# A change to a kernel

A Trainium2 kernel in raw Bass. Each change is traced through the code before it is run; then its result is given, and at the end why.

## The kernel

This version passes the check below. Parts that the changes do not touch are left out, as marked.

~~~python
from contextlib import ExitStack
import numpy as np
import concourse.bass as bass
from concourse import mybir
from concourse.alu_op_type import AluOpType as ALU
ACT = mybir.ActivationFunctionType
AX = mybir.AxisListType
# ... lines 8 to 13 stand in the diff
GB = 4
G = B // GB
G_PAIRS = G // 2
W = GB * P
LN_EPS = 1e-5
def allocator(nc, ctx, tag):
# ... lines 20 to 24 left out
    def sb(name, shape, dt=F32):
        return ctx.enter_context(nc.sbuf_tensor(f"{tag}_{name}", shape, dt))
    def ps(name, shape, dt=F32):
        return ctx.enter_context(nc.psum_tensor(f"{tag}_{name}", shape, dt))
    def sem(name):
        held.append(nc.alloc_semaphore(f"{tag}_{name}"))
        return held[-1]
    return sb, ps, sem
class Norm:
    UNROLL = 8
    def __init__(self, sb, sem):
# ... lines 36 to 78 left out
        ins = nc.vector.tensor_scalar(out4[:, b, :], X[:, n, :], norm.mean[:, bass.ds(n, 1)], norm.rstd[:, bass.ds(n, 1)],
                                      ALU.subtract, ALU.mult)
# ... lines 81 to 83 left out
class Chain:
    def __init__(self, eng, sem, base=0, done=0):
        self.eng, self.sem, self.base, self.done = eng, sem, base, done
# ... lines 87 to 90 left out
def laplacian(nc, sh, w, S):
    with ExitStack() as ctx:
        sb, ps, sem = allocator(nc, ctx, "lap")
# ... lines 94 to 96 left out
        cols = sb("cols", [P, 6])
# ... lines 98 to 105 left out
        block = ctx.enter_context(nc.Block())
        @block.sync
        def _(sp):
            sp.dma_start(adj[:, :], w["adj"]).then_inc(loaded, 16)
        @block.gpsimd
        def _(pool):
            pool.memset(ones[:, :], 1.0).then_inc(ones_ok, 1)
        @block.tensor
        def _(pe):
            pe.wait_ge(loaded, 16)
            pe.wait_ge(ones_ok, 1)
            nc.tensor.matmul(p[:, 0:1], adj[:, :], ones[:, :], start=True, stop=True).then_inc(sums_mm, 1)
            for n in range(2):
                pe.wait_ge(steps, (12, 14)[n])
                nc.tensor.transpose(p[:, 0:P], work[:, :], sh.ident[:, :]).then_inc(turn_mm, 1)
        @block.scalar
        def _(act):
            act.wait_ge(steps, 7)
            nc.scalar.activation(root, degree, ACT.Sqrt).then_inc(root_ok, 1)
# ... lines 125 to 148 left out
def tridiagonal(nc, sh, S, G, tri):
    with ExitStack() as ctx:
        sb, ps, sem = allocator(nc, ctx, "tri")
        below = sb("below", [P, P])
        before = sb("before", [P, P])
        after = sb("after", [P, P])
# ... lines 155 to 192 left out
        block = ctx.enter_context(nc.Block())
        @block.gpsimd
        def _(pool):
            for m in (below, before, after, ones):
                pool.memset(m[:, :], 1.0).then_inc(masks, 1)
            pool.wait_ge(masks, 4)
            pool.affine_select(out=below[:, :], in_=below[:, :], compare_op=ALU.is_gt, fill=0.0, base=0,
                               pattern=[[-1, P]], channel_multiplier=1).then_inc(masks, 1)
            pool.affine_select(out=before[:, :], in_=before[:, :], compare_op=ALU.is_equal, fill=0.0, base=-1,
                               pattern=[[-1, P]], channel_multiplier=1).then_inc(masks, 1)
            pool.affine_select(out=after[:, :], in_=after[:, :], compare_op=ALU.is_equal, fill=0.0, base=1,
                               pattern=[[-1, P]], channel_multiplier=1).then_inc(masks, 1)
        @block.scalar
        def _(act):
            with act.Fori(0, P - 2) as k:
                act.wait_ge(norm_mm, k + 1)
                nc.scalar.activation(nrm[:, :], p_n[:, 0:1], ACT.Sqrt).then_inc(norm_ok, 1)
                act.wait_ge(v_mm, k + 1)
                nc.scalar.copy(v_row[:, :], p_v[:, 0:P]).then_inc(v_ok, 1)
# ... lines 212 to 227 left out
        def _(dve):
# ... lines 229 to 233 left out
            with dve.Fori(0, P - 2) as k:
# ... lines 235 to 238 left out
                nc.vector.tensor_scalar(sgn2[:, :], p_s[:, 1:2], 0.0, 2.0, ALU.is_ge, ALU.mult).then_inc(hs, 1)
# ... lines 240 to 287 left out
def eigenvalues(nc, sh, tri, scaled, lam):
    PARTS, ROUNDS, UNROLL = 64, 2, 8
    POINTS = PARTS - 1
# ... lines 291 to 293 left out
    with ExitStack() as ctx:
        sb, ps, sem = allocator(nc, ctx, "eval")
# ... lines 296 to 307 left out
        count = sb("count", [P, POINTS])
# ... lines 309 to 320 left out
        block = ctx.enter_context(nc.Block())
        @block.gpsimd
        def _(pool):
            exact = dict(allow_small_or_imprecise_dtypes=True)
            pool.iota(kk[:, :], pattern=[[1, POINTS]], base=1, channel_multiplier=0, **exact).then_inc(iota_ok, 1)
            pool.iota(kk_all[:, :], pattern=[[1, POINTS]], base=1, channel_multiplier=POINTS, **exact).then_inc(iota_ok, 1)
            pool.iota(j[:, :], pattern=[[0, 1]], base=0, channel_multiplier=1, **exact).then_inc(iota_ok, 1)
            pool.iota(j_row[:, :], pattern=[[1, P]], base=0, channel_multiplier=0, **exact).then_inc(iota_ok, 1)
            pool.memset(ones[:, :], 1.0).then_inc(iota_ok, 1)
        @block.tensor
        def _(pe):
            pe.wait_ge(iota_ok, 5)
            pe.wait_ge(found_ok, 1)
            nc.tensor.matmul(p_found[:, 0:1], found[:, :], ones[:, :], start=True, stop=True).then_inc(found_mm, 1)
# ... lines 335 to 398 left out
        sb, ps, sem = allocator(nc, ctx, "evec")
# ... lines 400 to 436 left out
        block = ctx.enter_context(nc.Block())
        @block.gpsimd
        def _(pool):
            pool.iota(rev[:, :], pattern=[[-1, P]], base=P, channel_multiplier=0,
                      allow_small_or_imprecise_dtypes=True).then_inc(iota_ok, 1)
            pool.partition_all_reduce(lmax[:, :], lam[:, :], P, bass.bass_isa.ReduceOp.absmax).then_inc(lam_max, 1)
        @block.scalar
        def _(act):
            act.wait_ge(sq_ok, 1)
            nc.scalar.activation(s2[:, :], s1[:, :], ACT.Sqrt).then_inc(root_ok, 1)
# ... lines 447 to 527 left out
def back_and_refine(nc, sh, S, G, Y, U, UT):
    NEAR = 4e-6
    with ExitStack() as ctx:
        sb, ps, sem = allocator(nc, ctx, "ref")
# ... lines 532 to 539 left out
        E = sb("E", [P, P])
        ones = sb("ones", [P, P])
        cols = sb("cols", [P, 3])
# ... lines 543 to 547 left out
        block = ctx.enter_context(nc.Block())
        @block.gpsimd
        def _(pool):
            pool.memset(ones[:, :], 1.0).then_inc(ones_ok, 1)
# ... lines 552 to 608 left out
def l0_gnn(nc, sh, w):
    X = sh.X
    with ExitStack() as ctx:
        sb, ps, sem = allocator(nc, ctx, "l0g")
        U = sb("U", [P, P])
        UT = sb("UT", [P, P])
        with ExitStack() as inner:
            sbi, _, _ = allocator(nc, inner, "eig")
# ... lines 617 to 630 left out
        b1 = sb("b1", [P, 1])
        b2 = sb("b2", [P, P])
# ... lines 633 to 650 left out
        block = ctx.enter_context(nc.Block())
        @block.sync
        def _(sp):
            sp.dma_start(w1[:, :], w["L0_gnn_W1"]).then_inc(loaded, 16)
            sp.dma_start(w2[:, :], w["L0_gnn_W2"]).then_inc(loaded, 16)
            sp.dma_start(b1[:, :], w["L0_gnn_b1"].rearrange("(p a) -> p a", a=1)).then_inc(loaded, 16)
            sp.dma_start(b2[:, :], w["L0_gnn_b2"].partition_broadcast(P)).then_inc(loaded, 16)
# ... lines 658 to 677 left out
        def _(act):
            norm_deviation(nc, act, norm, sh)
            act.wait_ge(loaded, 16 * 4)
            with act.Fori(0, G_PAIRS) as i:
                for s in range(2):
                    g = i * 2 + s
                    act.wait_ge(agg_mm, g + 1)
                    nc.scalar.copy(agg[:, s, :], p_a[:, s, :]).then_inc(agg_ok, 1)
                for s in range(2):
                    g = i * 2 + s
                    act.wait_ge(h_mm, g + 1)
                    nc.scalar.activation(h[:, s, :], p_h[:, s, :], ACT.Relu, bias=b1[:, :]).then_inc(h_ok, 1)
# ... lines 690 to 709 left out
def l1_gnn(nc, sh, w):
    H = w["L1_gnn_W1"].shape[0]
    C = H // P
    X = sh.X
    with ExitStack() as ctx:
        sb, ps, sem = allocator(nc, ctx, "l1g")
# ... lines 716 to 766 left out
        y_ok = sem("y_ok")
        y_mm = sem("y_mm")
        x_ok = sem("x_ok")
        block = ctx.enter_context(nc.Block())
        @block.sync
        def _(sp):
            sp.dma_start(adj[:, :], w["adj"]).then_inc(loaded, 16)
            sp.dma_start(w1n[:, :, :], w["L1_gnn_W1"].rearrange("(c p) d -> p c d", p=P)).then_inc(loaded, 16)
            sp.dma_start(w2n[:, :], w["L1_gnn_W2"]).then_inc(loaded, 16)
            for k, name in enumerate(("b1", "g1", "be1")):
                sp.dma_start(vec1[:, k, :], w["L1_gnn_" + name].rearrange("(c p) -> p c", p=P)).then_inc(loaded, 16)
            for k, name in enumerate(("b2", "g2", "be2")):
                sp.dma_start(vec2[:, k:k + 1], w["L1_gnn_" + name].rearrange("(p a) -> p a", a=1)).then_inc(loaded, 16)
        @block.gpsimd
        def _(pool):
            pool.memset(ones[:, :], 1.0).then_inc(ones_ok, 1)
# ... lines 783 to 892 left out
        def _(pe):
# ... lines 894 to 928 left out
            with pe.Fori(0, G // 2) as i:
                for s in range(2):
                    g = i * 2 + s
                    pe.wait_ge(y_ok, g + 1)
# ... lines 933 to 936 left out
                    ins.then_inc(y_mm, 1)
SLOPE = 0.2
def l2_gnn(nc, sh, w):
    HEADS, DH = w["L2_gnn_a"].shape
    E = w["L2_gnn_src"].shape[0]
# ... lines 942 to 945 left out
    X = sh.X
    assert T * E <= 512 and U * E <= 512 and T * BH <= 512
    with ExitStack() as ctx:
        sb, ps, sem = allocator(nc, ctx, "l2g")
# ... lines 950 to 996 left out
        p_y = ps("p_y", [P, 2, 512])
# ... lines 998 to 1019 left out
        y_mm = sem("y_mm")
        y_ok = sem("y_ok")
        o_mm = sem("o_mm")
        x_ok = sem("x_ok")
        block = ctx.enter_context(nc.Block())
        LOADS = 8
        @block.sync
        def _(sp):
            sp.dma_start(adj[:, :], w["adj"]).then_inc(loaded, 16)
            for k, name in enumerate(("W_lin", "W_val", "W_out")):
                sp.dma_start(wn[:, k, :], w["L2_gnn_" + name]).then_inc(loaded, 16)
            sp.dma_start(a_b[:, :], w["L2_gnn_a"].rearrange("h d -> (h d)").partition_broadcast(P)).then_inc(loaded, 16)
            sp.dma_start(ends_i[:, 0, :], w["L2_gnn_src"].rearrange("(t p) -> p t", p=P)).then_inc(loaded, 16)
            sp.dma_start(ends_i[:, 1, :], w["L2_gnn_dst"].rearrange("(t p) -> p t", p=P)).then_inc(loaded, 16)
            sp.dma_start(src_ri[:, :], w["L2_gnn_src"].partition_broadcast(P)).then_inc(loaded, 16)
        @block.gpsimd
        def _(pool):
            small = dict(allow_small_or_imprecise_dtypes=True)
            pool.iota(order[:, :], pattern=[[P, T]], base=0, channel_multiplier=1, **small).then_inc(iota_ok, 1)
            pool.iota(place_r[:, :], pattern=[[1, E]], base=0, channel_multiplier=0, **small).then_inc(iota_ok, 1)
            pool.iota(node[:, :], pattern=[[0, 1]], base=0, channel_multiplier=1, **small).then_inc(iota_ok, 1)
            pool.iota(node_r[:, :], pattern=[[1, P]], base=0, channel_multiplier=0, **small).then_inc(iota_ok, 1)
            pool.memset(tiny[:, :], 1e-8).then_inc(iota_ok, 1)
        @block.vector
        def _(dve):
# ... lines 1045 to 1085 left out
            nc.vector.scalar_tensor_tensor(out=last[:, :], in0=upto[:, :], scalar=-1.0, in1=order[:, :],
                                           op0=ALU.add, op1=ALU.is_equal).then_inc(pre, 1)
# ... lines 1088 to 1094 left out
            nc.vector.tensor_copy(wT[:, :, :], p_y[:, 1, 0:3 * P].rearrange("p (k n) -> p k n", k=3)).then_inc(pre, 1)
# ... lines 1096 to 1127 left out
            nc.vector.tensor_copy(top_e[:, :, :], p_y[:, 1, 0:T * BH].rearrange("p (t k) -> p t k", t=T)).then_inc(soft, 1)
# ... lines 1129 to 1154 left out
        def _(act):
# ... lines 1156 to 1158 left out
            with act.Fori(0, G // 2) as i:
                for s in range(2):
                    g = i * 2 + s
                    act.wait_ge(turn_mm, g + 1)
                    nc.scalar.copy(xt[:, s, :], p_y[:, s, :]).then_inc(xt_ok, 1)
# ... lines 1164 to 1175 left out
            with act.Fori(0, G // 2) as i:
                for s in range(2):
                    g = i * 2 + s
                    act.wait_ge(y_mm, g + 1)
                    nc.scalar.copy(yT[:, s, :], p_y[:, s, :]).then_inc(y_ok, 1)
        @block.tensor
        def _(pe):
# ... lines 1183 to 1248 left out
            with pe.Fori(0, G // 2) as i:
# ... lines 1250 to 1257 left out
                for s in range(2):
                    g = i * 2 + s
                    pe.wait_ge(av_ok, g + 1)
                    for b in range(GB):
                        for t in range(T):
                            ins = nc.tensor.matmul(p_y[:, s, bass.ts(b, P)], av[:, s, t, bass.ts(b, P)], src_e[:, t, :],
                                                   start=t == 0, stop=t == T - 1)
                    ins.then_inc(y_mm, 1)
                for s in range(2):
                    g = i * 2 + s
                    pe.wait_ge(y_ok, g + 1)
# ... lines 1269 to 1273 left out
def l2_scores(nc, sh, w):
    M, K = w["L2_ffn_att_src"].shape
# ... lines 1276 to 1286 stand in the diff
        sb, ps, sem = allocator(nc, ctx, "l2s")
        norm = Norm(sb, sem)
# ... lines 1289 to 1298 left out
        z_own = sb("z_own", [P, B, M])
        sums = sb("sums", [P, B, MSG])
# ... lines 1301 to 1311 stand in the diff
        g_dst = sb("g_dst", [P, 2, TB, DST])
        z = sb("z", [P, 2, TB, M])
        msg = sb("msg", [P, 2, TB, MSG])
        row1 = sb("row1", [P, 2, TB, P])
        graph1 = sb("graph1", [P, 2, TB, B])
        wide = sb("wide", [P, 2, B, MSG])
        p_t = ps("p_t", [P, 2, 512])
        p_h = ps("p_h", [P, 2, 512])
        p_sum = ps("p_sum", [P, 3, 512])
# ... lines 1321 to 1327 stand in the diff
        xt_ok = sem("xt_ok")
        h_mm = sem("h_mm")
        h_ok = sem("h_ok")
        own_seq = sem("own_seq")
# ... lines 1332 to 1341 stand in the diff
        rows_in = [sem("rows_in_0"), sem("rows_in_1")]
        z_seq = sem("z_seq")
# ... lines 1344 to 1346 left out
        tile_mm = sem("tile_mm")
        all_mm = sem("all_mm")
# ... lines 1349 to 1425 stand in the diff
            sp.dma_start(wg[:, :], w["L2_ffn_W_gat"]).then_inc(loaded, 16)
            sp.dma_start(att[:, 0, :], w["L2_ffn_att_src"].rearrange("m k -> (m k)").partition_broadcast(P)).then_inc(loaded, 16)
            sp.dma_start(att[:, 1, :], w["L2_ffn_att_dst"].rearrange("m k -> (m k)").partition_broadcast(P)).then_inc(loaded, 16)
            for k, name in enumerate(("b_gat", "ln_gamma", "ln_beta")):
                sp.dma_start(affine[:, k, :], w["L2_ffn_" + name].partition_broadcast(P)).then_inc(loaded, 16)
            sp.wait_ge(own_seq, 8)
            sp.dma_start(table_src.rearrange("(b n) f -> n b f", n=P), own[:, :, :]).then_inc(tables_ok, 16)
            sp.dma_start(table_dst.rearrange("(b n) f -> n b f", n=P), dst_row[:, :, :]).then_inc(tables_ok, 16)
            sp.wait_ge(tables_ok, 32)
        @block.gpsimd
        def _(pool):
            pool.iota(col_r[:, :], pattern=[[1, P]], base=0, channel_multiplier=0, **small).then_inc(iota_ok, 1)
            pool.wait_ge(own_seq, 3)
            pool.partition_all_reduce(bound[:, :], top[:, :], P, bass.bass_isa.ReduceOp.max).then_inc(top_ok, 1)
            pool.wait_ge(tables_ok, 32)
            turns = pool.value_load(pairs[0:1, 0:1], min_val=1, max_val=L // (2 * TB))
            def gather(j, s):
                pool.wait_ge(idx_ok, j + 1)
                pool.sem_inc(idx_seen, 1)
                for k in range(TB):
                    pool.indirect_dma_start(out=g_src[:, s, k, :], out_offset=None, in_=table_src,
                                            in_offset=bass.IndirectOffsetOnAxis(ap=idx[:, s, 0, k:k + 1], axis=0))\
# ... lines 1448 to 1456 left out
            for s in range(2):
                pool.wait_ge(rows_in[s], (turns + 1) * (2 * TB * 16))
                pool.sem_inc(idx_seen, 1)
        @block.vector
        def _(dve):
# ... lines 1462 to 1501 left out
            dve.wait_ge(own_exp, 1)
            nc.vector.tensor_tensor(feats.rearrange("p b (m k) -> p b m k", m=M), feats.rearrange("p b (m k) -> p b m k", m=M),
# ... lines 1504 to 1513 stand in the diff
                    dve.wait_ge(idx_ok, j + 1)
                    nc.vector.tensor_tensor(row1[:, s, :, :], col.broadcast_to([P, TB, P]),
                                            idx[:, s, 2, :].unsqueeze(2).broadcast_to([P, TB, P]), ALU.is_equal)
                elif part == 1:
                    nc.vector.tensor_tensor(graph1[:, s, :, :], col[:, :, 0:B].broadcast_to([P, TB, B]),
                                            idx[:, s, 3, :].unsqueeze(2).broadcast_to([P, TB, B]), ALU.is_equal)
                    dve.wait_ge(rows_in[s], fills * (2 * TB * 16))
                    nc.vector.tensor_tensor(z[:, s, :, :], g_src[:, s, :, F:MSG], g_dst[:, s, :, 0:M], ALU.add).then_inc(z_seq, 1)
                elif part == 2:
# ... lines 1523 to 1525 left out
                elif part == 3:
# ... lines 1527 to 1529 left out
                else:
                    dve.wait_ge(w_ok, j + 1)
                    nc.vector.tensor_tensor(msg[:, s, :, 0:F].rearrange("p t (m k) -> p t m k", m=M),
                                            g_src[:, s, :, 0:F].rearrange("p t (m k) -> p t m k", m=M),
                                            msg[:, s, :, F:MSG].unsqueeze(3).broadcast_to([P, TB, M, K]), ALU.mult).then_inc(msg_ok, 1)
            PARTS = {2: 0, 3: 1, 4: 2, 5: 3, 7: 4}
            def widen(j, s, fills_next):
                dve.wait_ge(msg_ok, j + 1)
                for k in range(TB):
                    dve.wait_ge(tile_mm, j * TB + k + 1)
# ... lines 1540 to 1549 left out
            turns = dve.value_load(pairs[0:1, 0:1], min_val=1, max_val=L // (2 * TB))
# ... lines 1551 to 1596 left out
            nc.vector.tensor_scalar(sh.scores[:, :, :], sh.scores[:, :, :], 1.0 / M, None, ALU.mult).then_inc(end_seq, 1)
            dve.wait_ge(end_seq, 16)
        @block.scalar
        def _(act):
# ... lines 1601 to 1614 left out
            turns = act.value_load(pairs[0:1, 0:1], min_val=1, max_val=L // (2 * TB))
            def weights(j, s):
# ... lines 1617 to 1625 left out
        def _(pe):
# ... lines 1627 to 1648 left out
            turns = pe.value_load(pairs[0:1, 0:1], min_val=1, max_val=L // (2 * TB))
            with pe.Fori(0, turns) as i:
                for s in range(2):
                    for t in range(TB):
                        pe.wait_ge(wide_ok, (i * 2 + s) * TB + t + 1)
# ... lines 1654 to 1667 left out
    X = sh.X
    with ExitStack() as ctx:
        sb, ps, sem = allocator(nc, ctx, "l3g")
# ... lines 1671 to 1705 left out
        block = ctx.enter_context(nc.Block())
        @block.sync
        def _(sp):
            sp.dma_start(adj[:, :], w["adj"]).then_inc(loaded, 16)
            sp.dma_start(w1[:, :], w["L3_gnn_W1"]).then_inc(loaded, 16)
            sp.dma_start(w2[:, :, :], w["L3_gnn_W2"].rearrange("(c p) n -> p c n", p=P)).then_inc(loaded, 16)
            sp.dma_start(w3[:, :, :], w["L3_gnn_W3"].rearrange("(c p) n -> p c n", p=P)).then_inc(loaded, 16)
# ... lines 1713 to 1798 left out
class Gate:
    def __init__(self, sb, sem, nb, E):
        self.nb, self.E = nb, E
# ... lines 1802 to 1813 left out
        self.seq = sem("gate_seq")
        self.gap_ok = sem("gate_gap_ok")
        self.ratio_ok = sem("gate_ratio_ok")
    def wide(self, v):
        return v.unsqueeze(2).broadcast_to([P, self.nb, self.E])
CHOOSE_STEPS = 4
def choose(nc, dve, gate, L, top, one, rev, base):
    nc.vector.tensor_reduce(top, L, AX.X, ALU.max).then_inc(gate.seq, 1)
    dve.wait_ge(gate.seq, base + 1)
    nc.vector.tensor_tensor(one, L, gate.wide(top), ALU.is_ge).then_inc(gate.seq, 1)
    dve.wait_ge(gate.seq, base + 2)
    nc.vector.tensor_tensor(gate.cand[:, :, :], one, rev, ALU.mult).then_inc(gate.seq, 1)
    dve.wait_ge(gate.seq, base + 3)
    nc.vector.tensor_reduce(gate.rank[:, :], gate.cand[:, :, :], AX.X, ALU.max).then_inc(gate.seq, 1)
    dve.wait_ge(gate.seq, base + 4)
    return nc.vector.tensor_tensor(one, gate.cand[:, :, :], gate.wide(gate.rank[:, :]), ALU.is_equal)
def gate_top2(nc, dve, gate, L, rev, w):
    one, two = gate.first[:, :, :], gate.second[:, :, :]
    c = CHOOSE_STEPS
    choose(nc, dve, gate, L, gate.m1[:, :], one, rev, 0).then_inc(gate.seq, 1)
    dve.wait_ge(gate.seq, c + 1)
    nc.vector.scalar_tensor_tensor(out=gate.rest[:, :, :], in0=one, scalar=-BIG, in1=L, op0=ALU.mult,
                                   op1=ALU.add).then_inc(gate.seq, 1)
    dve.wait_ge(gate.seq, c + 2)
    choose(nc, dve, gate, gate.rest[:, :, :], gate.m2[:, :], two, rev, c + 2).then_inc(gate.seq, 1)
    nc.vector.tensor_tensor(gate.gap[:, :], gate.m2[:, :], gate.m1[:, :], ALU.subtract).then_inc(gate.gap_ok, 1)
    dve.wait_ge(gate.ratio_ok, 1)
    nc.vector.tensor_scalar(gate.den[:, :], gate.ratio[:, :], 1.0, None, ALU.add).then_inc(gate.seq, 1)
    dve.wait_ge(gate.seq, 2 * c + 4)
    nc.vector.reciprocal(gate.w1[:, :], gate.den[:, :]).then_inc(gate.seq, 1)
    dve.wait_ge(gate.seq, 2 * c + 5)
    nc.vector.tensor_tensor(gate.w2[:, :], gate.w1[:, :], gate.ratio[:, :], ALU.mult)
    nc.vector.tensor_tensor(one, one, gate.wide(gate.w1[:, :]), ALU.mult).then_inc(gate.seq, 1)
    dve.wait_ge(gate.seq, 2 * c + 6)
    nc.vector.tensor_tensor(two, two, gate.wide(gate.w2[:, :]), ALU.mult).then_inc(gate.seq, 1)
    dve.wait_ge(gate.seq, 2 * c + 7)
# ... lines 1850 to 1853 left out
class Bias:
    def __init__(self, sb, ps, sem, E, p_turn, p_sum):
        self.E = E
        self.nb = P // E
        self.wide = sb("bias_wide", [P, self.nb, P])
        self.turned = sb("bias_turned", [P, B // self.nb, P])
        self.p_turn, self.p_sum = p_turn, p_sum
        self.loaded = sem("bias_loaded")
        self.blocked = sem("bias_blocked")
        self.turn_mm = sem("bias_turn_mm")
        self.turn_ok = sem("bias_turn_ok")
        self.sum_mm = sem("bias_sum_mm")
        self.sum_ok = sem("bias_sum_ok")
def bias_load(nc, sp, bias, b2):
    for r in range(bias.nb):
        sp.dma_start(bias.wide[r * bias.E:(r + 1) * bias.E, :, :],
                     b2.unsqueeze(1).broadcast_to([bias.E, bias.nb, P])).then_inc(bias.loaded, 16)
def bias_block(nc, pool, bias):
# ... lines 1872 to 1876 left out
    pool.affine_select(out=v, in_=v, compare_op=ALU.is_ge, fill=0.0, base=bias.E - 1,
                       pattern=[[bias.E, bias.nb], [0, P]], channel_multiplier=-1).then_inc(bias.blocked, 1)
def bias_tensor(nc, pe, bias, weights, ident):
    flat = weights.rearrange("p b e -> p (b e)")
    for k in range(B // bias.nb):
        ins = nc.tensor.transpose(bias.p_turn[:, bass.ts(k, P)], flat[:, bass.ts(k, P)], ident)
# ... lines 1883 to 1886 left out
    for k in range(B // bias.nb):
        for q in range(bias.nb // GB):
            if n >= 2:
                pe.wait_ge(bias.sum_ok, n - 1)
            nc.tensor.matmul(bias.p_sum[:, n % 2, :], bias.turned[:, k, :], bias.wide[:, bass.ts(q, GB), :],
                             start=True, stop=True).then_inc(bias.sum_mm, 1)
            n += 1
def bias_vector(nc, dve, bias, X):
    dve.wait_ge(bias.turn_mm, 1)
    K = B // bias.nb
    nc.vector.tensor_copy(bias.turned[:, :, :], bias.p_turn[:, 0:K * P].rearrange("p (k n) -> p k n", k=K)).then_inc(bias.turn_ok, 1)
    for n in range(G):
        dve.wait_ge(bias.sum_mm, n + 1)
# ... lines 1900 to 1906 stand in the diff
    X = sh.X
    with ExitStack() as ctx:
        sb, ps, sem = allocator(nc, ctx, tag)
# ... lines 1910 to 1920 left out
        weights = sb("weights", [P, B, E])
        p_h = ps("p_h", [P, 4, 512])
        p_y = ps("p_y", [P, 2, 512])
        p_t = ps("p_t", [P, 2, 512])
        bias = Bias(sb, ps, sem, E, p_t[:, 0, :], p_y)
# ... lines 1926 to 1937 left out
        gate_ok = sem("gate_ok")
        h_mm = sem("h_mm")
# ... lines 1940 to 1945 stand in the diff
            dev2 = sb("dev2", [P, B])
            ratio = sb("ratio", [P, B])
            var1 = sb("var1", [P, B])
        if scores is None:
            wr = sb("wr", [P, E])
            brb = sb("brb", [P, E])
        else:
            logits = scores
        loads = 3 + (2 if gains is not None else 0) + (2 if scores is None else 0)
        block = ctx.enter_context(nc.Block())
        @block.sync
        def _(sp):
            sp.dma_start(w1[:, :, :], W1.rearrange("e d h -> d e h")).then_inc(loaded, 16)
            sp.dma_start(w2[:, :, :, :].rearrange("p e c n -> p (e c) n"),
                         W2.rearrange("e (c p) n -> p (e c) n", p=P)).then_inc(loaded, 16)
            sp.dma_start(b1c[:, :, :].rearrange("p e c -> p (e c)"),
                         b1.rearrange("e (c p) -> p (e c)", p=P)).then_inc(loaded, 16)
            if gains is not None:
                sp.dma_start(gT[:, :], gains.rearrange("e d -> d e")).then_inc(loaded, 16)
                sp.dma_start(sT[:, :], shifts.rearrange("e d -> d e")).then_inc(loaded, 16)
            if scores is None:
                sp.dma_start(wr[:, :], Wr).then_inc(loaded, 16)
                sp.dma_start(brb[:, :], br.partition_broadcast(P)).then_inc(loaded, 16)
            bias_load(nc, sp, bias, b2)
        @block.gpsimd
        def _(pool):
# ... lines 1972 to 1977 stand in the diff
            norm_inverse(nc, dve, norm)
            dve.wait_ge(loaded, 16 * loads)
            if gains is not None:
# ... lines 1981 to 2001 left out
            if scores is None:
                dve.wait_ge(logit_ok, G)
                if gains is not None:
                    nc.vector.tensor_tensor(logits[:, :, :], logits[:, :, :], gate.wide(dev2[:, :]),
# ... lines 2006 to 2009 left out
                dve.wait_ge(logit_ok, G + (2 if gains is not None else 1))
            gate_top2(nc, dve, gate, logits[:, :, :], rev[:, :, :], weights[:, :, :]).then_inc(gate_ok, 1)
            bias_vector(nc, dve, bias, X)
# ... lines 2013 to 2028 stand in the diff
            if gains is not None:
                act.wait_ge(again_ok, 2)
                nc.scalar.activation(dev2[:, :], var1[:, :], ACT.Sqrt, bias=sh.eps[:, :]).then_inc(dev2_ok, 1)
            with act.Fori(0, G // 2) as i:
# ... lines 2033 to 2037 left out
                if scores is None:
                    for s in range(2):
                        g = i * 2 + s
                        act.wait_ge(logit_mm, g + 1)
                        nc.scalar.copy(logits[:, bass.ts(g, GB), :],
                                       p_y[:, s, 0:GB * E].rearrange("p (b e) -> p b e", b=GB)).then_inc(logit_ok, 1)
            gate_ratio(nc, act, gate)
            act.sem_inc(h_ok, H_BANKS)
            with act.Fori(0, G) as g:
                for e in range(E):
                    act.wait_ge(y_mm, g * E + e + 1)
                    for c in range(C):
                        k = (e * C + c) % H_BANKS
                        act.wait_ge(h_mm, g * E * C + e * C + c + 1)
                        nc.scalar.activation(h[:, e % H_BUFFERS, c, :], p_h[:, k, :], ACT.Gelu,
                                             bias=b1c[:, e, c:c + 1]).then_inc(h_ok, 1)
        @block.tensor
        def _(pe):
# ... lines 2056 to 2083 left out
            pe.sem_inc(y_mm, H_BUFFERS)
# ... lines 2085 to 2090 left out
            def rows(g, e):
                pe.wait_ge(h_ok, g * E * C + (e + 1) * C + H_BANKS)
                pe.wait_ge(y_ok, g * E + e + 1)
# ... lines 2094 to 2097 left out
                ins.then_inc(y_mm, 1)
# ... lines 2099 to 2108 left out
def gate_top1(nc, dve, gate, L, p_l, bg, rev, w, g):
    base = g * GATE1_STEPS
    one = gate.first[:, :, :]
    nc.vector.tensor_tensor(L, p_l, bg, ALU.add).then_inc(gate.seq, 1)
    dve.wait_ge(gate.seq, base + 1)
    choose(nc, dve, gate, L, gate.m1[:, :], one, rev, base + 1).then_inc(gate.seq, 1)
    nc.vector.tensor_tensor(gate.rest[:, :, :], L, gate.wide(gate.m1[:, :]), ALU.subtract).then_inc(gate.gap_ok, 1)
    dve.wait_ge(gate.ratio_ok, g + 1)
    nc.vector.tensor_reduce(gate.den[:, :], gate.second[:, :, :], AX.X, ALU.add).then_inc(gate.seq, 1)
    dve.wait_ge(gate.seq, base + 7)
    nc.vector.reciprocal(gate.w1[:, :], gate.den[:, :]).then_inc(gate.seq, 1)
    dve.wait_ge(gate.seq, base + 8)
    nc.vector.tensor_tensor(w, one, gate.wide(gate.w1[:, :]), ALU.mult).then_inc(gate.seq, 1)
    dve.wait_ge(gate.seq, base + 9)
# ... lines 2123 to 2125 left out
def l0_ffn(nc, sh, w):
    E, H, _ = w["L0_ffn_Wd"].shape
# ... lines 2128 to 2130 left out
    Y_BANKS, H_BUFFERS = 2, 2
    X = sh.X
    with ExitStack() as ctx:
        sb, ps, sem = allocator(nc, ctx, "l0f")
# ... lines 2135 to 2146 left out
        weights = sb("weights", [P, B, E])
# ... lines 2148 to 2151 left out
        p_y = ps("p_y", [P, Y_BANKS, 512])
        bias = Bias(sb, ps, sem, E, p_l, p_y)
# ... lines 2154 to 2161 left out
        y_mm = sem("y_mm")
        y_free = sem("y_free")
        sum_seq = sem("sum_seq")
        block = ctx.enter_context(nc.Block())
        @block.sync
        def _(sp):
            sp.dma_start(w1[:, :], w["L0_ffn_W1"]).then_inc(loaded, 16)
            sp.dma_start(wg[:, :, :], w["L0_ffn_Wg"].rearrange("(c p) e -> p c e", p=P)).then_inc(loaded, 16)
            sp.dma_start(b1c[:, :], w["L0_ffn_b1"].rearrange("(c p) -> p c", p=P)).then_inc(loaded, 16)
            sp.dma_start(bgb[:, :], w["L0_ffn_bg"].partition_broadcast(P)).then_inc(loaded, 16)
            for c in range(C):
                sp.dma_start(wd[:, c, :, :], w["L0_ffn_Wd"][:, c * P:(c + 1) * P, :].rearrange("e p n -> p e n"))\
                  .then_inc(loaded, 16)
            bias_load(nc, sp, bias, w["L0_ffn_bd"])
        @block.gpsimd
        def _(pool):
            pool.iota(rev[:, :, :], pattern=[[0, GB], [-1, E]], base=E, channel_multiplier=0,
                      allow_small_or_imprecise_dtypes=True).then_inc(rev_ok, 1)
            bias_block(nc, pool, bias)
        @block.vector
        def _(dve):
# ... lines 2183 to 2192 left out
            dve.sem_inc(y_free, Y_BANKS)
# ... lines 2194 to 2197 left out
            def gather(g, b):
                n = g * GB + b
                for half in range(2):
                    k = g * ROUNDS + 2 * b + half
                    dve.wait_ge(y_mm, k + 1 + H_BUFFERS * ROUNDS)
# ... lines 2203 to 2207 left out
                    dve.wait_ge(y_free, k + 1 + Y_BANKS)
# ... lines 2209 to 2227 left out
        def _(act):
            norm_deviation(nc, act, norm, sh)
            with act.Fori(0, G // 2) as i:
                for s in range(2):
                    g = i * 2 + s
                    act.wait_ge(turn_mm, g + 1)
                    nc.scalar.copy(xT[:, g, :], p_y[:, s, :]).then_inc(xT_ok, 1)
            def gelus(g, s):
                act.wait_ge(y_mm, (g + 1) * ROUNDS)
# ... lines 2237 to 2245 left out
        def _(pe):
# ... lines 2247 to 2257 left out
            pe.sem_inc(y_mm, H_BUFFERS * ROUNDS)
# ... lines 2259 to 2272 left out
            def rows(g, s, b):
                for half in range(2):
                    pe.wait_ge(y_free, g * ROUNDS + 2 * b + half + 1)
                    for c in range(C):
                        ins = nc.tensor.matmul(p_y[:, half, :], h[:, s, c, bass.ts(b, P)],
                                               wd[:, c, half * HALF:(half + 1) * HALF, :], start=c == 0, stop=c == C - 1)
                    ins.then_inc(y_mm, 1)
# ... lines 2280 to 2293 left out
            group(G - 1, 1, True)
            pe.wait_ge(sum_seq, 2 * ROUNDS * G)
# ... lines 2296 to 2302 stand in the diff
STAGES = {"L0_gnn": l0_gnn, "L0_ffn": l0_ffn, "L1_gnn": l1_gnn, "L1_ffn": l1_ffn, "L2_gnn": l2_gnn, "L2_ffn": l2_ffn, "L3_gnn": l3_gnn, "L3_ffn": l3_ffn}
class Shared:
    pass
def program(nc, w, out, stages=None):
    with ExitStack() as ctx:
        def sb(name, shape):
            return ctx.enter_context(nc.sbuf_tensor(f"all_{name}", shape, F32))
        sh = Shared()
        sh.X = sb("X", [P, B, P])
        sh.ident = sb("ident", [P, P])
# ... lines 2313 to 2332 stand in the diff
        def _(pool):
            pool.memset(sh.eps[:, :], LN_EPS)
            pool.memset(sh.zeros[:, :], 0.0)
            pool.memset(sh.ident[:, :], 0.0).then_inc(zeroed, 1)
            pool.wait_ge(zeroed, 1)
            pool.affine_select(out=sh.ident[:, :], in_=sh.ident[:, :], compare_op=ALU.not_equal, fill=1.0, base=0,
                               pattern=[[-1, P]], channel_multiplier=1).then_inc(made, 1)
            pool.wait_ge(made, 1)
def end(nc, sh, out):
    with ExitStack() as ctx:
        sb, ps, sem = allocator(nc, ctx, "end")
        x_out = sem("x_out")
        block = ctx.enter_context(nc.Block())
        @block.sync
        def _(sp):
            sp.dma_start(out.rearrange("b n d -> n b d"), sh.X[:, :, :]).then_inc(x_out, 16)
            sp.wait_ge(x_out, 16)
INPUTS = ['x', 'adj', 'L0_gnn_W1', 'L0_gnn_b1', 'L0_gnn_W2', 'L0_gnn_b2', 'L0_ffn_W1', 'L0_ffn_b1', 'L0_ffn_Wg',
          'L0_ffn_bg', 'L0_ffn_Wd', 'L0_ffn_bd', 'L1_gnn_W1', 'L1_gnn_b1', 'L1_gnn_g1', 'L1_gnn_be1', 'L1_gnn_W2',
          'L1_gnn_b2', 'L1_gnn_g2', 'L1_gnn_be2', 'L1_ffn_Wr', 'L1_ffn_br', 'L1_ffn_ln_g', 'L1_ffn_ln_b', 'L1_ffn_W1',
# ... lines 2353 to 2369 left out
~~~

## The check

Each version is built for the chip and then run in the instruction-level simulator with its race detector on. The run must end, and the outputs must be finite and agree with the reference within bounds. A version can fail by a data race, a semaphore race, a deadlock, NaN or inf, wrong values, a read of memory that it has not written, or a refusal by the build. The simulator fills memory that was never written with NaN and refuses most reads of bytes that still belong to an earlier tile.

## Change 1, to the kernel above

~~~diff
--- before.py
+++ after.py
@@ -8,6 +8,7 @@
 F32 = mybir.dt.float32
 BF16 = mybir.dt.bfloat16
 I32 = mybir.dt.int32
+I16 = mybir.dt.int16
 U32 = mybir.dt.uint32
 P = 128
 B = 64
@@ -1276,11 +1277,9 @@
     F = M * K
     MSG = F + M
     DST = 2 * M
-    EDGES = w["L2_ffn_edge_index"].shape[1]
-    L = EDGES // P
-    NODES = B * P
+    L = list_length(w)
     SHIFT = P.bit_length() - 1
-    TB = 8
+    pairs = sh.pairs
     BANKS = [(0, 24), (24, 24), (48, 16)]
     X = sh.X
     with ExitStack() as ctx:
@@ -1301,11 +1300,6 @@
         mean = sb("mean", [P, B])
         var = sb("var", [P, B])
         dev = sb("dev", [P, B])
-        src = sb("src", [P, L + 2 * TB], I32)
-        dst = sb("dst", [P, L + 2 * TB], I32)
-        count = sb("count", [P, 1])
-        longest = sb("longest", [P, 1])
-        pairs = sb("pairs", [P, 1], I32)
         col_r = sb("col_r", [P, P])
         idx = sb("idx", [P, 2, 4, TB], I32)
         g_src = sb("g_src", [P, 2, TB, MSG])
@@ -1321,7 +1315,6 @@
         table_src = nc.dram_tensor("table_src", (NODES, MSG), F32, kind="Internal").ap()
         table_dst = nc.dram_tensor("table_dst", (NODES, DST), F32, kind="Internal").ap()
         loaded = sem("loaded")
-        edges_in = sem("edges_in")
         iota_ok = sem("iota_ok")
         xn_ok = sem("xn_ok")
         turn_mm = sem("turn_mm")
@@ -1332,10 +1325,6 @@
         top_ok = sem("top_ok")
         tables_ok = sem("tables_ok")
         own_exp = sem("own_exp")
-        list_seq = sem("list_seq")
-        moved = sem("moved")
-        longest_ok = sem("longest_ok")
-        pairs_ok = sem("pairs_ok")
         idx_seq = sem("idx_seq")
         idx_ok = sem("idx_ok")
         idx_seen = sem("idx_seen")
@@ -1349,77 +1338,6 @@
         end_seq = sem("end_seq")
         dev_ok = sem("dev_ok")
         small = dict(allow_small_or_imprecise_dtypes=True)
-        with ExitStack() as inner:
-            def sbi(name, shape, dt=F32):
-                return inner.enter_context(nc.sbuf_tensor(f"l2s_{name}", shape, dt))
-            away = sbi("away", [P, 2, L])
-            step = sbi("step", [P, L], I32)
-            dist = sbi("dist", [P, 2, L], I32)
-            block = inner.enter_context(nc.Block())
-            @block.sync
-            def _(sp):
-                e = w["L2_ffn_edge_index"].rearrange("k (p t) -> k p t", p=P)
-                sp.dma_start(src[:, 0:L], e[0]).then_inc(edges_in, 16)
-                sp.dma_start(dst[:, 0:L], e[1]).then_inc(edges_in, 16)
-            @block.gpsimd
-            def _(pool):
-                pool.wait_ge(list_seq, 3)
-                pool.partition_all_reduce(longest[:, :], count[:, :], P, bass.bass_isa.ReduceOp.max).then_inc(longest_ok, 1)
-            @block.vector
-            def _(dve):
-                dve.wait_ge(edges_in, 32)
-                nc.vector.tensor_scalar(src[:, 0:L], src[:, 0:L], NODES - 1, None, ALU.min)
-                nc.vector.tensor_scalar(away[:, 0, :], dst[:, 0:L], NODES, None, ALU.is_ge).then_inc(list_seq, 1)
-                dve.wait_ge(list_seq, 1)
-                nc.vector.tensor_tensor_scan(away[:, 1, :], away[:, 0, :], away[:, 0, :], 0.0, ALU.add,
-                                             ALU.bypass).then_inc(list_seq, 1)
-                dve.wait_ge(list_seq, 2)
-                nc.vector.tensor_scalar(count[:, :], away[:, 1, L - 1:L], -1.0, float(L), ALU.mult, ALU.add).then_inc(list_seq, 1)
-                nc.vector.tensor_scalar(away[:, 0, :], away[:, 0, :], -1.0, 1.0, ALU.mult, ALU.add).then_inc(list_seq, 1)
-                dve.wait_ge(list_seq, 4)
-                nc.vector.tensor_tensor(dist[:, 0, :], away[:, 0, :], away[:, 1, :], ALU.mult).then_inc(list_seq, 1)
-                n = 5
-                dve.wait_ge(list_seq, n)
-                bit, now = 1, 0
-                while bit < L:
-                    nc.vector.tensor_scalar(step[:, :], dist[:, now, :], bit, None, ALU.bitwise_and).then_inc(list_seq, 1)
-                    n += 1
-                    dve.wait_ge(list_seq, n)
-                    nc.vector.scalar_tensor_tensor(out=dist[:, 1 - now, :], in0=step[:, :], scalar=0, in1=dist[:, now, :],
-                                                   op0=ALU.is_equal, op1=ALU.mult).then_inc(list_seq, 1)
-                    n += 1
-                    dve.wait_ge(list_seq, n)
-                    nc.vector.copy_predicated(dist[:, 1 - now, 0:L - bit], step[:, bit:L], dist[:, now, bit:L])
-                    nc.vector.copy_predicated(src[:, 0:L - bit], step[:, bit:L], src[:, bit:L])
-                    nc.vector.copy_predicated(dst[:, 0:L - bit], step[:, bit:L], dst[:, bit:L]).then_inc(list_seq, 1)
-                    n += 1
-                    dve.wait_ge(list_seq, n)
-                    bit, now = 2 * bit, 1 - now
-                nc.vector.memset(src[:, L:L + 2 * TB], 0)
-                nc.vector.memset(dst[:, L:L + 2 * TB], NODES)
-                nc.vector.tensor_scalar(away[:, 0, :], away[:, 1, :], 0.0, None, ALU.mult).then_inc(list_seq, 1)
-                n += 1
-                dve.wait_ge(list_seq, n)
-                nc.vector.tensor_scalar(away[:, 0, :], away[:, 0, :], 1.0, None, ALU.add).then_inc(list_seq, 1)
-                n += 1
-                dve.wait_ge(list_seq, n)
-                nc.vector.tensor_tensor_scan(away[:, 1, :], away[:, 0, :], away[:, 0, :], 0.0, ALU.add,
-                                             ALU.bypass).then_inc(list_seq, 1)
-                n += 1
-                dve.wait_ge(list_seq, n)
-                nc.vector.tensor_scalar(away[:, 0, :], away[:, 1, :], count[:, 0:1], float(NODES), ALU.is_gt,
-                                        ALU.mult).then_inc(list_seq, 1)
-                n += 1
-                dve.wait_ge(list_seq, n)
-                nc.vector.tensor_tensor(dst[:, 0:L], dst[:, 0:L], away[:, 0, :], ALU.max).then_inc(list_seq, 1)
-                n += 1
-                dve.wait_ge(longest_ok, 1)
-                nc.vector.tensor_scalar(pairs[:, :], longest[:, :], 1.0, float(2 * TB - 1), ALU.max, ALU.add).then_inc(list_seq, 1)
-                n += 1
-                dve.wait_ge(list_seq, n)
-                nc.vector.tensor_scalar(pairs[:, :], pairs[:, :], (2 * TB).bit_length() - 1, None,
-                                        ALU.arith_shift_right).then_inc(pairs_ok, 1)
-                dve.wait_ge(pairs_ok, 1)
         block = ctx.enter_context(nc.Block())
         @block.sync
         def _(sp):
@@ -1504,10 +1422,13 @@
                                     head(own[:, :, F:MSG]), ALU.mult).then_inc(own_seq, 1)
             def indices(j, s):
                 cols = bass.ds(j * TB, TB)
-                nc.vector.tensor_copy(idx[:, s, 0, :], src[:, cols])
-                nc.vector.tensor_scalar(idx[:, s, 2, :], dst[:, cols], P - 1, None, ALU.bitwise_and)
-                nc.vector.tensor_scalar(idx[:, s, 3, :], dst[:, cols], SHIFT, None, ALU.arith_shift_right)
-                nc.vector.tensor_scalar(idx[:, s, 1, :], dst[:, cols], NODES - 1, None, ALU.min).then_inc(idx_ok, 1)
+                word = sh.edges[:, cols]
+                nc.vector.tensor_scalar(idx[:, s, 0, :], word, SRC_MASK, None, ALU.bitwise_and)
+                nc.vector.tensor_scalar(idx[:, s, 3, :], word, 16 + SHIFT, None, ALU.arith_shift_right)
+                nc.vector.tensor_scalar(idx[:, s, 1, :], word, 16, None, ALU.arith_shift_right).then_inc(idx_seq, 1)
+                dve.wait_ge(idx_seq, j + 1)
+                nc.vector.tensor_scalar(idx[:, s, 2, :], idx[:, s, 1, :], P - 1, None, ALU.bitwise_and)
+                nc.vector.tensor_scalar(idx[:, s, 1, :], idx[:, s, 1, :], NODES - 1, None, ALU.min).then_inc(idx_ok, 1)
             def message(j, s, fills, part):
                 col = col_r[:, :].unsqueeze(1)
                 if part == 0:
@@ -1900,7 +1821,87 @@
         xg = X[:, bass.ts(n, GB), :]
         nc.vector.tensor_tensor(xg, xg, bias.p_sum[:, n % 2, :].rearrange("p (b d) -> p b d", b=GB),
                                 ALU.add).then_inc(bias.sum_ok, 1)
-def experts_top2(nc, sh, w, tag, W1, b1, W2, b2, Wr=None, br=None, gains=None, shifts=None, scores=None):
+TB = 8
+NODES = B * P
+SRC_MASK = 2 ** 16 - 1
+def list_length(w):
+    return w["L2_ffn_edge_index"].shape[1] // P
+def edge_ends(sh):
+    return sh.edges[:, :].bitcast(I16).rearrange("p (t k) -> p t k", k=2)
+class Lists:
+    def __init__(self, sb, sem, sh, L):
+        self.sh, self.L = sh, L
+        self.step = sb("list_step", [P, L], I16)
+        self.dist = sb("list_dist", [P, 2, L], I16)
+        self.count = sb("list_count", [P, 1])
+        self.longest = sb("list_longest", [P, 1])
+        self.seq = sem("list_seq")
+        self.longest_ok = sem("longest_ok")
+        self.STEPS = (L - 1).bit_length()
+        self.TURNS = 2 + (self.STEPS + 1) // 2
+    def lengths(self, nc, pool):
+        pool.wait_ge(self.seq, 3)
+        pool.partition_all_reduce(self.longest[:, :], self.count[:, :], P, bass.bass_isa.ReduceOp.max)\
+            .then_inc(self.longest_ok, 1)
+    def part(self, nc, dve, turn, e):
+        L, step, dist, edges = self.L, self.step, self.dist, self.sh.edges
+        dst = edge_ends(self.sh)[:, :, 1]
+        if turn == 0:
+            self.begin(nc, dve, e, step, dist, dst[:, 0:L])
+        elif turn < self.TURNS - 1:
+            k = 2 * (turn - 1) + e // 3
+            if e >= 6 or k >= self.STEPS:
+                return
+            bit, now, base = 1 << k, k % 2, 5 + 3 * k
+            dve.wait_ge(self.seq, base + e % 3)
+            if e % 3 == 0:
+                nc.vector.tensor_scalar(step[:, :], dist[:, now, :], bit, None, ALU.bitwise_and).then_inc(self.seq, 1)
+            elif e % 3 == 1:
+                nc.vector.scalar_tensor_tensor(out=dist[:, 1 - now, :], in0=step[:, :], scalar=0, in1=dist[:, now, :],
+                                               op0=ALU.is_equal, op1=ALU.mult).then_inc(self.seq, 1)
+                nc.vector.copy_predicated(edges[:, 0:L - bit], step[:, bit:L], edges[:, bit:L])
+            else:
+                nc.vector.copy_predicated(dist[:, 1 - now, 0:L - bit], step[:, bit:L], dist[:, now, bit:L]).then_inc(self.seq, 1)
+        else:
+            self.end(nc, dve, e, step, dist, dst)
+    def begin(self, nc, dve, e, step, dist, dst):
+        L = self.L
+        if e == 0:
+            nc.vector.tensor_scalar(step[:, :], dst, float(NODES), None, ALU.is_ge).then_inc(self.seq, 1)
+        elif e == 1:
+            dve.wait_ge(self.seq, 1)
+            nc.vector.tensor_tensor_scan(dist[:, 1, :], step[:, :], step[:, :], 0.0, ALU.add, ALU.bypass).then_inc(self.seq, 1)
+        elif e == 2:
+            dve.wait_ge(self.seq, 2)
+            nc.vector.tensor_scalar(self.count[:, :], dist[:, 1, L - 1:L], -1.0, float(L), ALU.mult, ALU.add).then_inc(self.seq, 1)
+            nc.vector.tensor_scalar(step[:, :], step[:, :], -1.0, 1.0, ALU.mult, ALU.add).then_inc(self.seq, 1)
+        elif e == 3:
+            dve.wait_ge(self.seq, 4)
+            nc.vector.tensor_tensor(dist[:, 0, :], step[:, :], dist[:, 1, :], ALU.mult).then_inc(self.seq, 1)
+    def end(self, nc, dve, e, step, dist, dst):
+        L, base = self.L, 5 + 3 * self.STEPS
+        if e < 6:
+            dve.wait_ge(self.seq, base + e)
+        if e == 0:
+            nc.vector.memset(step[:, :], 1).then_inc(self.seq, 1)
+        elif e == 1:
+            nc.vector.tensor_tensor_scan(dist[:, 0, :], step[:, :], step[:, :], 0.0, ALU.add, ALU.bypass).then_inc(self.seq, 1)
+        elif e == 2:
+            nc.vector.tensor_scalar(step[:, :], dist[:, 0, :], self.count[:, 0:1], float(NODES), ALU.is_gt,
+                                    ALU.mult).then_inc(self.seq, 1)
+        elif e == 3:
+            nc.vector.memset(edge_ends(self.sh)[:, L:L + 2 * TB, 0], 0)
+            nc.vector.memset(dst[:, L:L + 2 * TB], NODES)
+            nc.vector.tensor_tensor(dst[:, 0:L], dst[:, 0:L], step[:, :], ALU.max).then_inc(self.seq, 1)
+        elif e == 4:
+            dve.wait_ge(self.longest_ok, 1)
+            nc.vector.tensor_scalar(self.sh.pairs[:, :], self.longest[:, :], 1.0, float(2 * TB - 1), ALU.max,
+                                    ALU.add).then_inc(self.seq, 1)
+        elif e == 5:
+            nc.vector.tensor_scalar(self.sh.pairs[:, :], self.sh.pairs[:, :], (2 * TB).bit_length() - 1, None,
+                                    ALU.arith_shift_right).then_inc(self.seq, 1)
+            dve.wait_ge(self.seq, base + 6)
+def experts_top2(nc, sh, w, tag, W1, b1, W2, b2, Wr=None, br=None, gains=None, shifts=None, scores=None, shorten=False):
     E, _, H = W1.shape
     H_BANKS, Y_BANKS, H_BUFFERS = 4, 2, 2
     C = H // P
@@ -1940,6 +1941,7 @@
         h_ok = sem("h_ok")
         y_mm = sem("y_mm")
         y_ok = sem("y_ok")
+        lists = Lists(sb, sem, sh, list_length(w)) if shorten else None
         if gains is not None:
             gT = sb("gT", [P, E])
             sT = sb("sT", [P, E])
@@ -1972,6 +1974,8 @@
             pool.iota(rev[:, :, :], pattern=[[0, B], [-1, E]], base=E, channel_multiplier=0,
                       allow_small_or_imprecise_dtypes=True).then_inc(rev_ok, 1)
             bias_block(nc, pool, bias)
+            if shorten:
+                lists.lengths(nc, pool)
         @block.vector
         def _(dve):
             norm_statistics(nc, dve, norm, X)
@@ -2013,16 +2017,23 @@
             dve.wait_ge(bias.sum_ok, G)
             dve.wait_ge(gate_ok, 1)
             dve.sem_inc(y_ok, Y_BANKS)
-            with dve.Fori(0, G) as g:
+            def take(g, e):
+                dve.wait_ge(y_mm, g * E + e + 1 + H_BUFFERS)
+                for c in range(GB):
+                    n = g * GB + c
+                    ins = nc.vector.scalar_tensor_tensor(out=X[:, n, :], in0=p_y[:, e % Y_BANKS, bass.ts(c, P)],
+                                                         scalar=weights[:, n, e:e + 1], in1=X[:, n, :],
+                                                         op0=ALU.mult, op1=ALU.add)
+                ins.then_inc(y_ok, 1)
+                dve.wait_ge(y_ok, g * E + e + 1 + Y_BANKS)
+            turns = lists.TURNS if shorten else 0
+            for g in range(turns):
                 for e in range(E):
-                    dve.wait_ge(y_mm, g * E + e + 1 + H_BUFFERS)
-                    for c in range(GB):
-                        n = g * GB + c
-                        ins = nc.vector.scalar_tensor_tensor(out=X[:, n, :], in0=p_y[:, e % Y_BANKS, bass.ts(c, P)],
-                                                             scalar=weights[:, n, e:e + 1], in1=X[:, n, :],
-                                                             op0=ALU.mult, op1=ALU.add)
-                    ins.then_inc(y_ok, 1)
-                    dve.wait_ge(y_ok, g * E + e + 1 + Y_BANKS)
+                    take(g, e)
+                    lists.part(nc, dve, g, e)
+            with dve.Fori(turns, G) as g:
+                for e in range(E):
+                    take(g, e)
         @block.scalar
         def _(act):
             norm_deviation(nc, act, norm, sh)
@@ -2296,7 +2307,7 @@
             bias_tensor(nc, pe, bias, weights, sh.ident[:, :])
 def l1_ffn(nc, sh, w):
     experts_top2(nc, sh, w, "l1f", w["L1_ffn_W1"], w["L1_ffn_b1"], w["L1_ffn_W2"], w["L1_ffn_b2"],
-                 Wr=w["L1_ffn_Wr"], br=w["L1_ffn_br"], gains=w["L1_ffn_ln_g"], shifts=w["L1_ffn_ln_b"])
+                 Wr=w["L1_ffn_Wr"], br=w["L1_ffn_br"], gains=w["L1_ffn_ln_g"], shifts=w["L1_ffn_ln_b"], shorten=True)
 def l3_ffn(nc, sh, w):
     experts_top2(nc, sh, w, "l3f", w["L3_ffn_W1"], w["L3_ffn_b1"], w["L3_ffn_W2"], w["L3_ffn_b2"],
                  Wr=w["L3_ffn_Wg"], br=w["L3_ffn_bg"])
@@ -2313,20 +2324,36 @@
         sh.eps = sb("eps", [P, 1])
         sh.zeros = sb("zeros", [P, P])
         sh.scores = sb("scores", [P, B, w["L2_ffn_W1"].shape[0]])
+        sh.edges = ctx.enter_context(nc.sbuf_tensor("all_edges", [P, list_length(w) + 2 * TB], I32))
+        sh.pairs = ctx.enter_context(nc.sbuf_tensor("all_pairs", [P, 1], I32))
         ctx.enter_context(nc.allow_non_contiguous_dma(reason="small vectors"))
         begin(nc, sh, w)
         for name in stages or STAGES:
             STAGES[name](nc, sh, w)
         end(nc, sh, out)
 def begin(nc, sh, w):
+    L = list_length(w)
     with ExitStack() as ctx:
         sb, ps, sem = allocator(nc, ctx, "begin")
+        wide = sb("wide", [P, 2, L], I32)
         x_in = sem("x_in")
+        edges_in = sem("edges_in")
+        packed = sem("packed")
         zeroed = sem("zeroed")
         made = sem("made")
         block = ctx.enter_context(nc.Block())
+        @block.vector
+        def _(dve):
+            edges = edge_ends(sh)
+            for k, most in enumerate((NODES - 1, NODES)):
+                dve.wait_ge(edges_in, (k + 1) * 16)
+                nc.vector.tensor_scalar(edges[:, 0:L, k], wide[:, k, :], float(most), None, ALU.min).then_inc(packed, 1)
+            dve.wait_ge(packed, 2)
         @block.sync
         def _(sp):
+            e = w["L2_ffn_edge_index"].rearrange("k (p t) -> k p t", p=P)
+            sp.dma_start(wide[:, 0, :], e[0]).then_inc(edges_in, 16)
+            sp.dma_start(wide[:, 1, :], e[1]).then_inc(edges_in, 16)
             sp.dma_start(sh.X[:, :, :], w["x"].rearrange("b n d -> n b d")).then_inc(x_in, 16)
             sp.wait_ge(x_in, 16)
         @block.gpsimd
~~~

### Trace

1. Hunks in order.
   - `I16` added.
   - `l2_scores`: takes `L` and `pairs` from outside; drops `src`, `dst`, `count`, `longest`, `pairs`, `edges_in`, `list_seq`, `moved`, `longest_ok`, `pairs_ok` and the whole inner block.
   - `indices`: unpacks `sh.edges`, with `idx_seq` between two groups.
   - New globals `TB`, `NODES`, `SRC_MASK`, and class `Lists` (`list_step`, `list_dist`, `list_count`, `list_longest`, `list_seq`, `longest_ok`).
   - `experts_top2`: `shorten`, Pool `lengths`, DVE `take` plus `part`, first `TURNS` groups unrolled.
   - `l1_ffn`: sets `shorten=True`.
   - `program`: `all_edges`, `all_pairs`.
   - `begin`: `wide`, `edges_in`, `packed`, a vector block, two more loads on SP.

2. Packing range. `NODES` is 64 * 128 = 8192. The low half holds at most 8191 and the high half at most 8192, and both fit int16. As an int32 word the largest is 8192 * 65536 + 8191, positive. `SRC_MASK` recovers the low half, a shift by 16 gives dst, and a shift by 16 + 7 = 23 gives dst // 128. The padding word has low 0 and high 8192, so idx 0 is 0, idx 3 is 64, idx 1 is min(8192, 8191) = 8191, idx 2 is 0. That equals the old values. Bitwise and shift forms work on raw bits, so words past 2^24 stay exact.

3. `indices` order. The three first instructions read `word`, and the third increments `idx_seq`. Trip j = 0 waits for 1, a middle trip j = 5 waits for 6. DVE is a strict FIFO and this is its own count, so the read of `idx[:, s, 1, :]` sees landed data. The `and` reads idx 1, then the in-place `min` rewrites it. Was `idx_seq` already incremented elsewhere? It was allocated before, and no printed line uses it; the rest is left out. Slot reuse waits sit partly in left-out lines.

4. Removed block. Its waits were `edges_in` 32, the `list_seq` chain, `longest_ok` and `pairs_ok`. `pairs` is now written at the last turn of `Lists`, in the L1 stage, with `dve.wait_ge(self.seq, base + 6)` before the block ends. The `value_load` calls come in a later stage's block, so the values exist before their first read when all stages run.

5. `Lists.part` counts. Turn 0: e = 0 gives 1, e = 1 gives 2, e = 2 gives 3 and 4, e = 3 gives 5. Step k = 0 has base 5: e = 0 waits 5 and makes 6, e = 1 waits 6 and makes 7, e = 2 waits 7 and makes 8. Step k = 1 (e = 3) has base 8 and waits 8. The formula `5 + 3 * k` matches. In turn t, k runs 2(t - 1) and 2(t - 1) + 1, so (STEPS + 1) // 2 middle turns cover every step provided E is at least 6; E is not printed.

6. Is the uncounted `copy_predicated` on `edges` ordered? It follows the counted product and reads `step` written at base + 1, already waited for. The later `dist` copy carries base + 3; engine order puts its completion after the `edges` copy, and the next `k` waits for that value before overwriting `step`. The next `edges` copy is covered too. The shift moves src and dst together under one mask, as the old pair did.

7. End turn. base = 5 + 3 * STEPS: e = 0 to 5 wait base to base + 5 and raise to base + 6. At e = 2, `step` is read by the scan at e = 1 and rewritten after its count. At e = 3, the max reads `step` after base + 3. At e = 4, `longest_ok` comes from Pool, which waits `self.seq` 3; `count` carries the third increment. No cycle: Pool's earlier `bias_block` does not need this list. Values of 8192 in int16 `step` fit.

8. `take` keeps the same counts: `y_mm` at g * E + e + 1 + 2, `y_ok` g * E + e + 1 + 2. `Fori(turns, G)` continues g from `turns`, so the totals are unchanged. `w` is a parameter of `experts_top2`, so `list_length(w)` resolves. `shorten=False` gives turns = 0.

9. `begin`, SP side: `sp.dma_start(wide[:, 0, :], e[0]).then_inc(edges_in, 16)` and straight after it `sp.dma_start(wide[:, 1, :], e[1]).then_inc(edges_in, 16)`. There is no wait between them, so both are in flight on one semaphore. DVE side: `dve.wait_ge(edges_in, (k + 1) * 16)`, which is 16 at k = 0 and 32 at k = 1.

10. Can the wait for 16 be met without all of `wide[:, 0, :]`? Each DMA adds +1 per participating SDMA engine, and the engines finish independently. With 12 counts from the first load and 4 from the second, the semaphore stands at 16 while four engines of the first still move data. The Trainium skill's DMA page gives exactly this case: two DMAs in flight on one semaphore let the lower wait pass early, and completion is not FIFO per issuing engine. Issue on the same SP queue therefore closes nothing. At k = 1 the full 32 is the sum of everything and is sound.

11. Is there another line that orders the k = 0 read? `x_in` is on SP only, and `packed` comes after the read. The old code waited for 32 before its first read. The other printed load waits, such as `act.wait_ge(loaded, 16 * 4)`, take the complete total. So the wait for 16 is one that increments of either load can meet, and the read of `wide[:, 0, :]` hangs on it.

12. Rest of `begin`: the two packed writes hit disjoint halves of each word, and `packed` 2 is waited for. The tail `L:L + 16` is written in the end turn before any read there; `edges[:, bit:L]` never reaches it. The int32 inputs are small, so fp32 `min` is exact.

13. Weighing. The riskiest item is the partial wait on `edges_in` in the first block of the program; it exists on every schedule as an ambiguous wait, whether or not stale data is read. The list arithmetic and its counts hold; int16 operands of the scan and of `copy_predicated` with a 16-bit mask over 32-bit data leave a smaller doubt about the build. The forecast is a semaphore race at `dve.wait_ge(edges_in, 16)`, with the data race on `wide` as its consequence.

Verdict before the run: it fails with a semaphore race (chance of passing: 10 in 100).

### Result

The version failed with a semaphore race.

~~~text
SemaphoreRace: DVE (I-53) waits for semaphore $101 begin_edges_in >= 16, which can be met by SP (I-59) (incremented it to 16) and also by SP (I-60) (incremented it to 32): on hardware the wait may pass after either.
~~~

## Trying a fix

Steps 9 to 11 found this: the wait of DVE (I-53) for begin_edges_in >= 16 is the k = 0 one, and SP (I-59) and SP (I-60) are the two `wide` loads. One wait for 32 counts both loads before the first read and needs no extra semaphore.

~~~diff
--- before.py
+++ after.py
@@ -2346,6 +2346,6 @@
         def _(dve):
             edges = edge_ends(sh)
+            dve.wait_ge(edges_in, 32)
             for k, most in enumerate((NODES - 1, NODES)):
-                dve.wait_ge(edges_in, (k + 1) * 16)
                 nc.vector.tensor_scalar(edges[:, 0:L, k], wide[:, k, :], float(most), None, ALU.min).then_inc(packed, 1)
             dve.wait_ge(packed, 2)
~~~

Only the two `wide` loads raise `edges_in`, so 32 needs every increment of both, and each half is packed after its data landed. The wait adds no cycle, because SP issues both loads without waiting for DVE. What remains is what the first message may hide: the int16 mask over int32 words in `copy_predicated`, the int16 scan, and `idx_seq` if a left-out line raises it. These are smaller doubts than the fault now closed. Chance of passing: 83 in 100.

The patched version passed the check.

The run confirms that the wait for 32 removes the semaphore race and that no second fault of the check was hidden behind it; the patched version was not run on a chip. The patch cures the fault but adds more order than needed. Packing the source half now also waits for the destination load, so that overlap is given up. The printed lines show no other partial wait of this kind.

## Why change 1 failed

The rule is that a wait on a semaphore which two DMAs in flight share is sound only for their full total. The Trainium skill's DMA page gives it: each engine adds its own +1, and completion is not FIFO per issuing engine. That page reports stale partitions on trn2 from this pattern, so a chip could pack stale source indices; this kernel was not run there. Before the change, one wait for 32 stood in front of the first read.

The trace in hindsight. The forecast of the trace was right, and steps 9 to 11 decided it. Step 5 rested on `E` being at least 6, which is not printed, and step 3 left slot reuse partly to omitted lines. Step 12 took the inputs as small without a printed line. Step 13 left a doubt about int16 operands of the scan and of `copy_predicated`; the patched version keeps those lines, so the build and the simulator accept them. The data race on `wide` that step 13 adds as a consequence is not in the message, and the patched version passed without one, since both reads follow the full count.

To carry over. When a change splits one wait for all loads into a wait per load, check that each load has its own semaphore, or that a later load is issued only after the earlier count has been waited for: a partial count on a semaphore that two loads in flight share does not say which DMA has landed, even when both are issued from the same queue.
